# Expert stage: bias-load and bias-ready signals moved onto the `stored` and `y_added` semaphores

A Trainium2 kernel in raw Bass, reviewed for correctness before it was run.

## The reference

~~~python
import numpy as np
import jax
import jax.numpy as jnp
def _softmax(x, axis=-1):
    return jax.nn.softmax(x, axis=axis)
def _gelu(x):
    return jax.nn.gelu(x, approximate=True)
def _silu(x):
    return jax.nn.silu(x)
def _sigmoid(x):
    return jax.nn.sigmoid(x)
def _layernorm(x, axis=-1, eps=1e-05):
    m = jnp.mean(x, axis=axis, keepdims=True)
    v = jnp.var(x, axis=axis, keepdims=True)
    return (x - m) / jnp.sqrt(v + eps)
def _scatter_add(tgt, idx, src, axis=0):
    return tgt.at[idx].add(src)
def _segment_sum(src, seg, n):
    return jax.ops.segment_sum(src, seg, n)
kernel_name = 'mk_lm_tower_d1_tok_ids512_r4_daef56'
def setup_inputs(seed: int=0):
    np.random.seed(seed)
    _w = jnp.asarray
    def _rec_inputs():
        import jax
        import jax.numpy as jnp
        _rk = jax.random.key(seed)
        x = jax.random.randint(jax.random.fold_in(_rk, 1), (16, 256), 0, 24, jnp.int32)
        fside_BS_position = jax.random.uniform(jax.random.fold_in(_rk, 21), (16, 256), jnp.float32, 0.0, 0.999927)
        return (x, fside_BS_position)
    x, fside_BS_position = _rec_inputs()
    def _L0_tok_setup():
        import jax, jax.numpy as jnp
        import numpy as np
        N_CHR = 24
        N_EMB = 128
        DIM = 128
        CHR_JUMP = 2.0
        TOPK = 10
        B, N = (4, 512)
        key = jax.random.key(seed)
        k1, k2, k3 = jax.random.split(key, 3)
        chromosome = jax.random.randint(k1, (B, N), 0, N_CHR, dtype=jnp.int32)
        position = jax.random.uniform(k2, (B, N), dtype=jnp.float32)
        embeddings = jax.random.normal(k3, (N_CHR * N_EMB, DIM), dtype=jnp.float32)
        centers = np.concatenate([np.linspace(0.0, 1.0, N_EMB) + n * CHR_JUMP for n in range(N_CHR)]).astype(np.float32)
        log_variances = jnp.full((N_CHR * N_EMB,), -5.0, dtype=jnp.float32)
        return {'chromosome': chromosome, 'position': position, 'embeddings': embeddings, 'centers': jnp.asarray(centers), 'log_variances': log_variances}
    _L0_tok_all = _L0_tok_setup()
    _L0_tok_in = {k: v for k, v in _L0_tok_all.items() if k in ('embeddings', 'centers', 'log_variances')}
    del _L0_tok_all
    def _L0_attn_setup():
        import jax, jax.numpy as jnp
        import numpy as np
        H, KVH, HD, DN, DR = (8, 2, 64, 32, 32)
        EPS = 1e-06
        ROPE_BASE = 500000.0
        def _rms(x, w):
            return w * (x * jax.lax.rsqrt(jnp.mean(x * x, axis=-1, keepdims=True) + EPS))
        def _rope_tables(T):
            inv_freq = 1.0 / ROPE_BASE ** (np.arange(0, DR, 2, dtype=np.float32) / DR)
            freqs = np.outer(np.arange(T, dtype=np.float32), inv_freq)
            emb = np.concatenate([freqs, freqs], axis=-1)
            return (jnp.asarray(np.cos(emb)), jnp.asarray(np.sin(emb)))
        def _apply_rope(x, cos, sin):
            x1, x2 = jnp.split(x, 2, axis=-1)
            rot = jnp.concatenate([-x2, x1], axis=-1)
            return x * cos[None, None] + rot * sin[None, None]
        key = jax.random.key(seed)
        ks = jax.random.split(key, 10)
        std = 0.02
        mup = (256.0 / 512.0) ** 0.5
        return {'x': jax.random.normal(ks[0], (4, 512, 128), jnp.float32), 'W_DQ': jax.random.normal(ks[1], (128, 64), jnp.float32) * std, 'W_UQ': jax.random.normal(ks[2], (64, H * DN), jnp.float32) * std, 'W_QR': jax.random.normal(ks[3], (64, H * DR), jnp.float32) * std, 'W_DKV': jax.random.normal(ks[4], (128, 128), jnp.float32) * std, 'W_UK': jax.random.normal(ks[5], (128, KVH * DN), jnp.float32) * std, 'W_UV': jax.random.normal(ks[6], (128, KVH * HD), jnp.float32) * std, 'W_KR': jax.random.normal(ks[7], (128, KVH * DR), jnp.float32) * std, 'W_VR': jax.random.normal(ks[8], (128, H * HD), jnp.float32) * std * mup, 'W_O': jax.random.normal(ks[9], (H * HD, 128), jnp.float32) * std * mup, 'q_ln_w': jnp.ones((64,), jnp.float32), 'kv_ln_w': jnp.ones((128,), jnp.float32), 'q_head_norm_w': jnp.ones((HD,), jnp.float32), 'k_head_norm_w': jnp.ones((HD,), jnp.float32)}
    _L0_attn_all = _L0_attn_setup()
    _L0_attn_in = {k: v for k, v in _L0_attn_all.items() if k in ('W_DQ', 'W_UQ', 'W_QR', 'W_DKV', 'W_UK', 'W_UV', 'W_KR', 'W_VR', 'W_O', 'q_ln_w', 'kv_ln_w', 'q_head_norm_w', 'k_head_norm_w')}
    del _L0_attn_all
    def _L0_ffn_setup():
        import jax, jax.numpy as jnp
        import numpy as np
        B, T, DIM = (2, 64, 128)
        E, H, K = (64, 256, 42)
        key = jax.random.key(seed)
        ks = jax.random.split(key, 7)
        s1 = 1.0 / np.sqrt(DIM).astype(np.float32)
        s2 = 1.0 / np.sqrt(H).astype(np.float32)
        return {'x': jax.random.normal(ks[0], (B, T, DIM), jnp.float32), 'w1': jax.random.uniform(ks[1], (E, DIM, H), jnp.float32, -s1, s1), 'b1': jax.random.uniform(ks[2], (E, H), jnp.float32, -s1, s1), 'w2': jax.random.uniform(ks[3], (E, H, DIM), jnp.float32, -s2, s2), 'b2': jax.random.uniform(ks[4], (E, DIM), jnp.float32, -s2, s2), 'router_w': jax.random.uniform(ks[5], (DIM, E), jnp.float32, -s1, s1), 'router_b': jax.random.uniform(ks[6], (E,), jnp.float32, -s1, s1)}
    _L0_ffn_all = _L0_ffn_setup()
    _L0_ffn_in = {k: v for k, v in _L0_ffn_all.items() if k in ('w1', 'b1', 'w2', 'b2', 'router_w', 'router_b')}
    del _L0_ffn_all
    return {'x': x, 'fside_BS_position': fside_BS_position, 'L0_tok_embeddings': _L0_tok_in['embeddings'], 'L0_tok_centers': _L0_tok_in['centers'], 'L0_tok_log_variances': _L0_tok_in['log_variances'], 'L0_attn_W_DQ': _L0_attn_in['W_DQ'], 'L0_attn_W_UQ': _L0_attn_in['W_UQ'], 'L0_attn_W_QR': _L0_attn_in['W_QR'], 'L0_attn_W_DKV': _L0_attn_in['W_DKV'], 'L0_attn_W_UK': _L0_attn_in['W_UK'], 'L0_attn_W_UV': _L0_attn_in['W_UV'], 'L0_attn_W_KR': _L0_attn_in['W_KR'], 'L0_attn_W_VR': _L0_attn_in['W_VR'], 'L0_attn_W_O': _L0_attn_in['W_O'], 'L0_attn_q_ln_w': _L0_attn_in['q_ln_w'], 'L0_attn_kv_ln_w': _L0_attn_in['kv_ln_w'], 'L0_attn_q_head_norm_w': _L0_attn_in['q_head_norm_w'], 'L0_attn_k_head_norm_w': _L0_attn_in['k_head_norm_w'], 'L0_ffn_w1': _L0_ffn_in['w1'], 'L0_ffn_b1': _L0_ffn_in['b1'], 'L0_ffn_w2': _L0_ffn_in['w2'], 'L0_ffn_b2': _L0_ffn_in['b2'], 'L0_ffn_router_w': _L0_ffn_in['router_w'], 'L0_ffn_router_b': _L0_ffn_in['router_b']}
def reference(x, fside_BS_position, L0_tok_embeddings, L0_tok_centers, L0_tok_log_variances, L0_attn_W_DQ, L0_attn_W_UQ, L0_attn_W_QR, L0_attn_W_DKV, L0_attn_W_UK, L0_attn_W_UV, L0_attn_W_KR, L0_attn_W_VR, L0_attn_W_O, L0_attn_q_ln_w, L0_attn_kv_ln_w, L0_attn_q_head_norm_w, L0_attn_k_head_norm_w, L0_ffn_w1, L0_ffn_b1, L0_ffn_w2, L0_ffn_b2, L0_ffn_router_w, L0_ffn_router_b):
    import jax
    import jax.numpy as jnp
    def _L0_tok_ref(chromosome, position, embeddings, centers, log_variances):
        import jax, jax.numpy as jnp
        import numpy as np
        N_CHR = 24
        N_EMB = 128
        DIM = 128
        CHR_JUMP = 2.0
        TOPK = 10
        B, N = (4, 512)
        pos = position + chromosome.astype(position.dtype) * CHR_JUMP
        variances = jnp.exp(log_variances)
        w = jnp.exp(-(pos[..., None] - centers) ** 2 / (2.0 * variances))
        w_top, idx = jax.lax.top_k(w, TOPK)
        w_top = w_top / jnp.sum(w_top, axis=-1, keepdims=True)
        emb = embeddings[idx]
        return jnp.einsum('bnk,bnkd->bnd', w_top, emb)
    def _L0_attn_ref(x, W_DQ, W_UQ, W_QR, W_DKV, W_UK, W_UV, W_KR, W_VR, W_O, q_ln_w, kv_ln_w, q_head_norm_w, k_head_norm_w):
        import jax, jax.numpy as jnp
        import numpy as np
        H, KVH, HD, DN, DR = (8, 2, 64, 32, 32)
        EPS = 1e-06
        ROPE_BASE = 500000.0
        def _rms(x, w):
            return w * (x * jax.lax.rsqrt(jnp.mean(x * x, axis=-1, keepdims=True) + EPS))
        def _rope_tables(T):
            inv_freq = 1.0 / ROPE_BASE ** (np.arange(0, DR, 2, dtype=np.float32) / DR)
            freqs = np.outer(np.arange(T, dtype=np.float32), inv_freq)
            emb = np.concatenate([freqs, freqs], axis=-1)
            return (jnp.asarray(np.cos(emb)), jnp.asarray(np.sin(emb)))
        def _apply_rope(x, cos, sin):
            x1, x2 = jnp.split(x, 2, axis=-1)
            rot = jnp.concatenate([-x2, x1], axis=-1)
            return x * cos[None, None] + rot * sin[None, None]
        B, T, D = x.shape
        cos, sin = _rope_tables(T)
        c_q = _rms(x @ W_DQ, q_ln_w)
        q_nope = (c_q @ W_UQ).reshape(B, T, H, DN).transpose(0, 2, 1, 3)
        q_rope = (c_q @ W_QR).reshape(B, T, H, DR).transpose(0, 2, 1, 3)
        c_kv = _rms(x @ W_DKV, kv_ln_w)
        k_nope = (c_kv @ W_UK).reshape(B, T, KVH, DN).transpose(0, 2, 1, 3)
        v = (c_kv @ W_UV).reshape(B, T, KVH, HD).transpose(0, 2, 1, 3)
        k_rope = (x @ W_KR).reshape(B, T, KVH, DR).transpose(0, 2, 1, 3)
        q_rope = _apply_rope(q_rope, cos, sin)
        k_rope = _apply_rope(k_rope, cos, sin)
        q = jnp.concatenate([q_nope, q_rope], axis=-1)
        k = jnp.concatenate([k_nope, k_rope], axis=-1)
        q = _rms(q, q_head_norm_w)
        k = _rms(k, k_head_norm_w)
        g = H // KVH
        k = jnp.repeat(k, g, axis=1)
        v = jnp.repeat(v, g, axis=1)
        scores = jnp.einsum('bhqd,bhkd->bhqk', q, k) * HD ** (-0.5)
        mask = jnp.tril(jnp.ones((T, T), dtype=bool))
        scores = jnp.where(mask, scores, -jnp.inf)
        attn_w = jax.nn.softmax(scores.astype(jnp.float32), axis=-1).astype(q.dtype)
        attn_out = jnp.einsum('bhqk,bhkd->bhqd', attn_w, v)
        v_res = (x @ W_VR).reshape(B, T, H, HD).transpose(0, 2, 1, 3)
        attn_out = attn_out + v_res
        out = attn_out.transpose(0, 2, 1, 3).reshape(B, T, H * HD)
        return out @ W_O
    def _L0_ffn_ref(x, w1, b1, w2, b2, router_w, router_b):
        import jax, jax.numpy as jnp
        import numpy as np
        B, T, DIM = (2, 64, 128)
        E, H, K = (64, 256, 42)
        Bb, Tt, C = x.shape
        N = Bb * Tt
        logits = x @ router_w + router_b
        probs = jax.nn.softmax(logits, axis=-1)
        top_w, top_idx = jax.lax.top_k(probs, K)
        top_w = jax.nn.softmax(top_w, axis=-1)
        xt = x.reshape(N, C)
        top_w = top_w.reshape(N, K)
        top_idx = top_idx.reshape(N, K)
        comb = jnp.zeros((N, E), x.dtype).at[jnp.arange(N)[:, None], top_idx].set(top_w)
        h = jax.nn.gelu(jnp.einsum('td,edh->teh', xt, w1) + b1, approximate=False)
        y = jnp.einsum('teh,ehd->ted', h, w2) + b2
        out = jnp.einsum('ted,te->td', y, comb)
        return out.reshape(Bb, Tt, C)
    h = _L0_tok_ref(x, fside_BS_position, L0_tok_embeddings, L0_tok_centers, L0_tok_log_variances)
    h = h + _L0_attn_ref(_layernorm(h, axis=-1), L0_attn_W_DQ, L0_attn_W_UQ, L0_attn_W_QR, L0_attn_W_DKV, L0_attn_W_UK, L0_attn_W_UV, L0_attn_W_KR, L0_attn_W_VR, L0_attn_W_O, L0_attn_q_ln_w, L0_attn_kv_ln_w, L0_attn_q_head_norm_w, L0_attn_k_head_norm_w)
    h = h + _L0_ffn_ref(_layernorm(h, axis=-1), L0_ffn_w1, L0_ffn_b1, L0_ffn_w2, L0_ffn_b2, L0_ffn_router_w, L0_ffn_router_b)
    return h
_drawn_inputs = setup_inputs
def setup_inputs(seed=0):
    import zlib
    import numpy as np
    out = dict(_drawn_inputs(seed))
    spreads = {'L0_tok_log_variances': (-5.0, 0.2),
     'L0_attn_q_ln_w': (1.0, 0.6),
     'L0_attn_kv_ln_w': (1.0, 0.6),
     'L0_attn_q_head_norm_w': (1.0, 0.6),
     'L0_attn_k_head_norm_w': (1.0, 0.6)}
    factors = {'L0_ffn_b1': 6.282, 'L0_ffn_b2': 3.278, 'L0_ffn_router_b': 3.076}
    for name, (base, spread) in spreads.items():
        noise = np.random.default_rng([zlib.crc32(name.encode()), seed]).standard_normal(out[name].shape)
        drawn = base * np.exp(spread * noise) if base else spread * noise
        out[name] = jnp.asarray(drawn.astype(out[name].dtype))
    for name, factor in factors.items():
        out[name] = (out[name] * factor).astype(out[name].dtype)
    return out
~~~

## The kernel before

This version passed the check below.

Parts that the change does not touch are left out, as marked.

~~~python
from contextlib import ExitStack
import numpy as np
import concourse.bass as bass
from concourse import mybir
F32 = mybir.dt.float32
F32R = mybir.dt.float32r
I32 = mybir.dt.int32
ACT = mybir.ActivationFunctionType
ALU = mybir.AluOpType
AX = mybir.AxisListType
P = 128
BATCH, SEQ, DIM = 16, 256, 128
TOKENS = BATCH * SEQ
TILES = TOKENS // P
CENTERS = 3072
CHUNKS = CENTERS // P
TOPK = 10
CHR_JUMP = 2.0
HEADS, KV, HD, DN, DR = 8, 2, 64, 32, 32
GROUP = HEADS // KV
LQ, LKV = 64, 128
EXPERTS, HIDDEN, ACTIVE = 64, 256, 42
DROPPED = EXPERTS - ACTIVE
RMS_EPS = 1e-6
LN_EPS = 1e-5
MARK = -3.0e38
MASKED = -1.0e30
GT = 512
SWEEP_TOKENS = 2 * GT
SWEEPS = TOKENS // SWEEP_TOKENS
WRING = 4
C_Q, C_KV, C_KR, C_COLS = 0, LQ, LQ + LKV, LQ + LKV + KV * DR + DIM
C_RES = C_COLS - DIM
NH = HEADS + KV
# ... lines 35 to 54 left out
def lm_tower(nc, tok, pos, emb, centers, logvar, w_dq, w_uq, w_qr, w_dkv, w_uk, w_uv, w_kr, w_vr, w_o,
             q_ln, kv_ln, q_hn, k_hn, w1, b1, w2, b2_rev, router_rev, router_b_rev, rope_cos, rope_sin, out):
    with ExitStack() as whole:
        def keep(name, shape, dt=F32):
            return whole.enter_context(nc.sbuf_tensor(name, shape, dt))
# ... lines 60 to 78 left out
        with ExitStack() as mid:
            qk = mid.enter_context(nc.sbuf_tensor("qk", [P, TILES, HEADS + KV, HD], F32))
            v_all = mid.enter_context(nc.sbuf_tensor("v_all", [P, TILES, KV * HD], F32))
            ss = mid.enter_context(nc.sbuf_tensor("ss", [P, TILES, 2], F32))
            hs = mid.enter_context(nc.sbuf_tensor("hs", [P, TILES, HEADS + KV], F32))
            with ExitStack() as first:
                c_raw = first.enter_context(nc.sbuf_tensor("c_raw", [P, TILES, C_COLS], F32))
# ... lines 86 to 88 left out
        with ExitStack() as last:
            x_hi = last.enter_context(nc.sbuf_tensor("x_hi", [P, TOKENS], F32R))
            x_lo = last.enter_context(nc.sbuf_tensor("x_lo", [P, TOKENS], F32R))
            comb_t = last.enter_context(nc.sbuf_tensor("comb_t", [P, TOKENS], F32R))
            route(nc, h, ident, ones_row, router_rev, router_b_rev, mv, rstd, x_hi, x_lo, comb_t)
            experts(nc, h, ident, pair_ident, x_hi, x_lo, comb_t, w1, b1, w2, b2_rev, out)
def setup(nc, tok, pos, w_dq, w_uq, w_qr, w_dkv, w_uk, w_uv, w_kr, w_vr, w_o, q_ln, kv_ln, q_hn, k_hn,
          rope_cos, rope_sin, ident, pair_ident, ones_row, causal, npos, w_latent, w_q, w_kv, w_out, k_scale,
          cos2, sin2):
    with ExitStack() as ctx:
        def sb(name, shape, dt=F32):
            return ctx.enter_context(nc.sbuf_tensor(name, shape, dt))
        def sem(name):
            return ctx.enter_context(nc.semaphore(name))
# ... lines 103 to 113 left out
        ps_pos = ctx.enter_context(nc.psum_tensor("ps_pos", [P, 512], F32))
        ps_vr = ctx.enter_context(nc.psum_tensor("ps_vr", [P, GROUP, P], F32))
        ps_m = ctx.enter_context(nc.psum_tensor("ps_m", [P, 512], F32))
# ... lines 117 to 209 left out
def embed(nc, emb, centers, logvar, h, ident, npos, mv):
    PARTS = 2
    PC = CHUNKS // PARTS
    with ExitStack() as ctx:
        def sb(name, shape, dt=F32):
            return ctx.enter_context(nc.sbuf_tensor(name, shape, dt))
        def sem(name):
            return ctx.enter_context(nc.semaphore(name))
# ... lines 218 to 230 left out
        ps_t = [ctx.enter_context(nc.psum_tensor(f"ps_t{k}", [P, PC, P], F32)) for k in range(PARTS)]
        ps_h = ctx.enter_context(nc.psum_tensor("ps_h", [P, 2, 512], F32))
# ... lines 233 to 330 left out
def project(nc, h, ident, w_latent, mv, rstd, c_raw, ss):
    with ExitStack() as ctx:
        def sb(name, shape, dt=F32):
            return ctx.enter_context(nc.sbuf_tensor(name, shape, dt))
        def sem(name):
            return ctx.enter_context(nc.semaphore(name))
# ... lines 337 to 341 left out
        ps_x = ctx.enter_context(nc.psum_tensor("ps_x", [P, 2, 512], F32))
        ps_c = ctx.enter_context(nc.psum_tensor("ps_c", [P, 2, 512], F32))
# ... lines 344 to 405 left out
def heads(nc, ident, w_q, w_kv, cos2, sin2, c_raw, ss, qk, v_all, hs):
    with ExitStack() as ctx:
        def sb(name, shape, dt=F32):
            return ctx.enter_context(nc.sbuf_tensor(name, shape, dt))
        def sem(name):
            return ctx.enter_context(nc.semaphore(name))
# ... lines 412 to 419 left out
        ps_ct = ctx.enter_context(nc.psum_tensor("ps_ct", [P, 2, 512], F32))
        ps_q = ctx.enter_context(nc.psum_tensor("ps_q", [P, 2, 512], F32))
        ps_kv = ctx.enter_context(nc.psum_tensor("ps_kv", [P, 2, 512], F32))
# ... lines 423 to 503 left out
def attend(nc, h, ident, causal, w_out, k_scale, qk, v_all, hs, mv):
    UNITS = 2 * BATCH
    with ExitStack() as ctx:
        def sb(name, shape, dt=F32):
            return ctx.enter_context(nc.sbuf_tensor(name, shape, dt))
        def sem(name):
            return ctx.enter_context(nc.semaphore(name))
# ... lines 511 to 524 left out
        ps_s = ctx.enter_context(nc.psum_tensor("ps_s", [P, HEADS, SEQ], F32))
        ps_p = ctx.enter_context(nc.psum_tensor("ps_p", [P, HEADS, P], F32))
        ps_qy = ctx.enter_context(nc.psum_tensor("ps_qy", [P, GROUP, P], F32))
        ps_ko = ctx.enter_context(nc.psum_tensor("ps_ko", [P, GROUP, P], F32))
# ... lines 529 to 544 left out
        y_ready = sem("y_ready")
        y_added = sem("y_added")
        mv_step = sem("mv_step")
        block = ctx.enter_context(nc.Block(name="attend"))
# ... lines 549 to 602 left out
        def _(dve):
# ... lines 604 to 622 left out
            def add_y(u):
                link = chained(dve, mv_step, u * 2)
                dve.wait_ge(y_ready, u + 1)
                dve.tensor_tensor(h[:, u, :], h[:, u, :], ps_qy[:, 0, :], ALU.add).then_inc(y_added, 1)
                hold(dve, y_added, u + 1)
                link(dve.bn_stats(stats[:], h[:, u, :]))
                link(dve.bn_aggr(mvt[:], stats[:]))
# ... lines 630 to 650 left out
        def _(pe):
# ... lines 652 to 658 left out
            def turn_qk(u, r):
                q = r % 2
                pe.wait_ge(qk_normed, u + 1)
                after(pe, y_added, u - 2)
                after(pe, o_copied, u - 2)
                for j in range(GROUP):
# ... lines 665 to 707 left out
            for u in (UNITS - 2, UNITS - 1):
# ... lines 709 to 711 left out
                mix(u, u % 4, blocks_before(u, u))
                after(pe, y_added, u)
                project_out(u)
def route(nc, h, ident, ones_row, router_rev, router_b_rev, mv, rstd, x_hi, x_lo, comb_t):
    with ExitStack() as ctx:
        def sb(name, shape, dt=F32):
            return ctx.enter_context(nc.sbuf_tensor(name, shape, dt))
        def sem(name):
            return ctx.enter_context(nc.semaphore(name))
        rw = sb("rw", [P, EXPERTS])
        rb = sb("rb", [1, EXPERTS])
        shifted = sb("r_shifted", [P, TILES])
        root = sb("r_root", [P, TILES])
        xn = sb("r_xn", [P, 2, DIM])
        x_s = sb("x_s", [P, 2, P])
        neg_max = sb("r_neg_max", [P, 2, 1])
        e1 = sb("e1", [P, 2, EXPERTS])
        s1 = sb("s1", [P, 2, 1])
        r1 = sb("r1", [P, 2, 1])
        neg_r1 = sb("neg_r1", [P, 2, 1])
        neg_p = sb("neg_p", [P, 2, EXPERTS])
        left = sb("left", [P, EXPERTS])
        low = sb("low", [P, 8])
        e2 = sb("e2", [P, 2, EXPERTS])
        top = sb("top", [P, EXPERTS])
        s2 = sb("s2", [P, 1])
        r2 = sb("r2", [P, 1])
        c_hi = sb("c_hi", [P, EXPERTS], F32R)
        c_pair = sb("c_pair", [P, 2, 2 * EXPERTS])
        ps_x = ctx.enter_context(nc.psum_tensor("r_ps_x", [P, 2, 512], F32))
        ps_l = ctx.enter_context(nc.psum_tensor("ps_l", [P, 2, 512], F32))
        ps_c = ctx.enter_context(nc.psum_tensor("r_ps_c", [P, 2, 512], F32))
        loads = sem("r_loads")
        var_eps = sem("r_var_eps")
        rooted = sem("r_rooted")
        rstd_ready = sem("r_rstd_ready")
        normed = sem("r_normed")
        turned = sem("r_turned")
        x_copied = sem("r_x_copied")
        hi_ready = sem("hi_ready")
        x_used = sem("x_used")
        logits = sem("logits")
        max_ready = sem("r_max_ready")
        exp_one = sem("exp_one")
        probs = sem("probs")
        exp_two = sem("exp_two")
        top_step = sem("top_step")
        pair_ready = sem("pair_ready")
        pair_turned = sem("pair_turned")
        pair_copied = sem("pair_copied")
        block = ctx.enter_context(nc.Block(name="route"))
        def cols(t):
            return bass.ds(t * P, P)
        @block.sync
        def _(sp):
            sp.dma_start(rw[:], router_rev).then_inc(loads, 16)
            sp.dma_start(rb[:], router_b_rev.rearrange("(a n) -> a n", a=1)).then_inc(loads, 16)
        @block.scalar
        def _(act):
            act.wait_ge(var_eps, 1)
            act.activation(root[:], shifted[:], ACT.Sqrt).then_inc(rooted, 1)
            def copy_x(t, b):
                act.wait_ge(turned, t + 1)
                after(act, x_used, t - 1)
                act.activation(x_s[:, b, :], ps_x[:, b, 0:P], ACT.Copy).then_inc(x_copied, 1)
                act.activation(x_hi[:, cols(t)], ps_x[:, b, 0:P], ACT.Copy).then_inc(hi_ready, 1)
            def first_exp(t, b):
                act.wait_ge(max_ready, t + 1)
                act.activation(e1[:, b, :], ps_l[:, b, 0:EXPERTS], ACT.Exp, bias=neg_max[:, b, :],
                               accum_out=s1[:, b, :]).then_inc(exp_one, 1)
            def second_exp(t, b):
                act.wait_ge(probs, t + 1)
                act.activation(e2[:, b, :], neg_p[:, b, :], ACT.Exp, bias=neg_r1[:, b, :], scale=-1.0
                               ).then_inc(exp_two, 1)
            def copy_pair(t, b):
                act.wait_ge(pair_turned, t + 1)
                act.activation(comb_t[:, cols(t)], ps_c[:, b, 0:P], ACT.Copy).then_inc(pair_copied, 1)
            def step(t, b):
                copy_x(t, b)
                if not isinstance(t, int) or t >= 2:
                    copy_pair(t - 2, b)
                first_exp(t, b)
                second_exp(t, b)
            in_pairs(act, step, TILES)
            copy_pair(TILES - 2, 0)
            copy_pair(TILES - 1, 1)
        @block.gpsimd
        def _(pool):
            def step(t, b):
                pool.wait_ge(hi_ready, t + 1)
                pool.tensor_tensor(x_lo[:, cols(t)], x_s[:, b, :], x_hi[:, cols(t)].bitcast(F32), ALU.subtract
                                   ).then_inc(x_used, 1)
            in_pairs(pool, step, TILES)
        @block.vector
        def _(dve):
            dve.tensor_scalar(shifted[:], mv[:, :, 1], LN_EPS, None, ALU.add).then_inc(var_eps, 1)
            dve.wait_ge(rooted, 1)
            dve.reciprocal(rstd[:], root[:]).then_inc(rstd_ready, 1)
            dve.wait_ge(rstd_ready, 1)
            def norm(t, b):
                after(dve, turned, t - 1)
                dve.tensor_scalar(xn[:, b, :], h[:, t, :], mv[:, t, 0:1], rstd[:, bass.ds(t, 1)], ALU.subtract,
                                  ALU.mult).then_inc(normed, 1)
            def probabilities(t, b):
                dve.wait_ge(logits, t + 1)
                dve.tensor_reduce(neg_max[:, b, :], ps_l[:, b, 0:EXPERTS], AX.X, ALU.max, negate=True
                                  ).then_inc(max_ready, 1)
                dve.wait_ge(exp_one, t + 1)
            def choose(t, b):
                link = chained(dve, top_step, t * STEPS)
                link(dve.reciprocal(r1[:, b, :], s1[:, b, :]))
                dve.tensor_scalar(neg_r1[:, b, :], r1[:, b, :], -1.0, None, ALU.mult)
                dve.tensor_scalar(neg_p[:, b, :], e1[:, b, :], r1[:, b, :], -1.0, ALU.mult, ALU.mult
                                  ).then_inc(probs, 1)
                hold(dve, probs, t + 1)
                src = neg_p[:, b, :]
                for taken in range(0, DROPPED, 8):
                    link(dve.max(low[:], src))
                    if DROPPED - taken < 8:
                        link(dve.memset(low[:, DROPPED - taken:8], MARK))
                    link(dve.match_replace(left[:], low[:], src, MARK))
                    src = left[:]
                dve.wait_ge(exp_two, t + 1)
                link(dve.scalar_tensor_tensor(out=top[:], in0=left[:], scalar=MARK, in1=e2[:, b, :], op0=ALU.is_gt,
                                              op1=ALU.mult, accum_out=s2[:]))
                link(dve.reciprocal(r2[:], s2[:]))
                link(dve.tensor_scalar(c_hi[:], top[:], r2[:, 0:1], None, ALU.mult))
                after(dve, pair_turned, t - 1)
                dve.tensor_copy(c_pair[:, b, 0:EXPERTS], c_hi[:].bitcast(F32))
                dve.scalar_tensor_tensor(out=c_pair[:, b, EXPERTS:], in0=top[:], scalar=r2[:, 0:1],
                                         in1=c_hi[:].bitcast(F32), op0=ALU.mult, op1=ALU.subtract
                                         ).then_inc(pair_ready, 1)
            STEPS = 1 + 2 * 3 + 1 + 3
            norm(0, 0)
            def step(t, b):
                probabilities(t, b)
                choose(t, b)
            def both(t, b):
                if not isinstance(t, int) or t >= 1:
                    step(t - 1, 1 - b)
            norm(1, 1)
            step(0, 0)
            with dve.Fori(1, TILES // 2) as i:
                for b in range(2):
                    norm(i * 2 + b, b)
                    step(i * 2 + b - 1, 1 - b)
            step(TILES - 1, 1)
        @block.tensor
        def _(pe):
            pe.wait_ge(loads, 32)
            def logit(t, b):
                pe.wait_ge(x_copied, t + 1)
                after(pe, exp_one, t - 1)
                pe.matmul(ps_l[:, b, 0:EXPERTS], x_s[:, b, :], rw[:], start=True, stop=False)
                pe.matmul(ps_l[:, b, 0:EXPERTS], ones_row[:], rb[:], start=False, stop=True).then_inc(logits, 1)
            def turn_pair(t, b):
                pe.wait_ge(pair_ready, t + 1)
                after(pe, pair_copied, t - 1)
                pe.transpose(ps_c[:, b, 0:P], c_pair[:, b, :], ident[:]).then_inc(pair_turned, 1)
            def step(t, r):
                b = r % 2
                pe.wait_ge(normed, t + 1)
                after(pe, hi_ready, t - 1)
                pe.transpose(ps_x[:, b, 0:P], xn[:, b, :], ident[:]).then_inc(turned, 1)
                logit(t, b)
                if not isinstance(t, int) or t >= 2:
                    turn_pair(t - 2, b)
            in_pairs(pe, step, TILES, 4)
            turn_pair(TILES - 2, 0)
            turn_pair(TILES - 1, 1)
def experts(nc, h, ident, pair_ident, x_hi, x_lo, comb_t, w1, b1, w2, b2_rev, out):
    LAG = 4
    STEPS = 2 * EXPERTS
    RING = LAG
    BODY = 2 * WRING
    ROUNDS = EXPERTS // WRING
    HC = HIDDEN // P
    with ExitStack() as ctx:
        def sb(name, shape, dt=F32):
            return ctx.enter_context(nc.sbuf_tensor(name, shape, dt))
        def sem(name):
            return ctx.enter_context(nc.semaphore(name))
        w_raw = sb("w_raw", [P, WRING, 2, HIDDEN])
        w_hi = sb("w_hi", [P, WRING, 2, HIDDEN], F32R)
        w_lo = sb("w_lo", [P, WRING, 2, HIDDEN], F32R)
        sel = sb("sel", [P, WRING, P], F32R)
        b1_rows = sb("b1_rows", [EXPERTS, HIDDEN])
        b1_t = sb("b1_t", [P, HC, EXPERTS])
        b2_raw = sb("b2_raw", [P, DIM])
        b2_hi = sb("b2_hi", [P, DIM], F32R)
        b2_lo = sb("b2_lo", [P, DIM], F32R)
        act_out = sb("act_out", [P, 2, HC, GT])
        scaled = sb("scaled", [P, RING, HC, GT])
        s_hi = sb("s_hi", [P, RING, HC, GT], F32R)
        s_lo = sb("s_lo", [P, RING, HC, GT], F32R)
        y_t = sb("y_t", [P, 2, GT])
        y = sb("y", [P, 2 * GT // P, DIM])
        ps_h = ctx.enter_context(nc.psum_tensor("f_ps_h", [P, 2, HC, GT], F32))
        ps_c = ctx.enter_context(nc.psum_tensor("f_ps_c", [P, 2, GT], F32))
        ps_y = ctx.enter_context(nc.psum_tensor("f_ps_y", [P, 2, GT], F32))
        b_loads = sem("b_loads")
        w_in = [sem(f"w_in{k}") for k in range(WRING)]
        b1_turned = sem("b1_turned")
        b1_ready = sem("b1_ready")
        b2_step = sem("b2_step")
        w_split = sem("w_split")
        hidden = sem("hidden")
        gelu_done = sem("gelu_done")
        scaled_ready = sem("scaled_ready")
        hi_ready = sem("s_hi_ready")
        lo_ready = sem("s_lo_ready")
        summed = sem("summed")
        hi_copied = sem("hi_copied")
        y_copied = sem("y_copied")
        y_turned = sem("y_turned")
        y_added = sem("f_y_added")
        stored = sem("stored")
        block = ctx.enter_context(nc.Block(name="experts"))
        y_tokens = out.rearrange("b s d -> (b s) d").rearrange("(w t p) d -> w p t d", w=SWEEPS, p=P)
        @block.sync
        def _(sp):
            sp.dma_start(b1_rows[:], b1).then_inc(b_loads, 16)
            sp.dma_start(b2_raw[0:EXPERTS, :], b2_rev).then_inc(b_loads, 16)
            sp.dma_start(b2_raw[EXPERTS:P, :], b2_rev).then_inc(b_loads, 16)
            def load(in_sweep, r):
                sp.dma_start(w_raw[:, r, 0, :], w1[in_sweep]).then_inc(w_in[r], 16)
                sp.dma_start(w_raw[:, r, 1, :].rearrange("p (c n) -> p c n", c=HC),
                             w2[in_sweep].rearrange("(c p) n -> p c n", p=P)).then_inc(w_in[r], 16)
            def store(w):
                sp.wait_ge(y_added, w + 1)
                sp.dma_start(y_tokens[w], y[:]).then_inc(stored, 16)
            for r in range(WRING):
                load(r, r)
            with sp.Fori(1, ROUNDS) as i:
                for r in range(WRING):
                    sp.wait_ge(w_split, i * WRING + (r - WRING + 1))
                    load(i * WRING + r, r)
            with sp.Fori(1, SWEEPS) as w:
                with sp.Fori(0, ROUNDS) as i:
                    for r in range(WRING):
                        sp.wait_ge(w_split, w * EXPERTS + i * WRING + (r - WRING + 1))
                        load(i * WRING + r, r)
                store(w - 1)
            store(SWEEPS - 1)
            sp.wait_ge(stored, 16 * SWEEPS)
        @block.gpsimd
        def _(pool):
            def split(e, in_sweep, r, loaded, reuse):
                pool.wait_ge(w_in[r], loaded)
                if reuse:
                    hold(pool, summed, e * 2 - (2 * WRING - 2))
                pool.tensor_copy(w_hi[:, r], w_raw[:, r]).then_inc(hi_copied, 1)
                pool.tensor_copy(sel[:, r, :], pair_ident[:, bass.ds(EXPERTS - 1 - in_sweep, 1)].broadcast_to([P, P]))
                pool.wait_ge(hi_copied, e + 1)
                pool.tensor_tensor(w_lo[:, r], w_raw[:, r], w_hi[:, r].bitcast(F32), ALU.subtract
                                   ).then_inc(w_split, 1)
            for r in range(WRING):
                split(r, r, r, 32, False)
            with pool.Fori(1, ROUNDS) as i:
                for r in range(WRING):
                    split(i * WRING + r, i * WRING + r, r, i * 32 + 32, True)
            with pool.Fori(1, SWEEPS) as w:
                with pool.Fori(0, ROUNDS) as i:
                    for r in range(WRING):
                        split(w * EXPERTS + i * WRING + r, i * WRING + r, r, w * (32 * ROUNDS) + i * 32 + 32, True)
        @block.scalar
        def _(act):
            def gelu(S, e, r):
                hold(act, hidden, S + 1)
                for c in range(HC):
                    last = act.activation(act_out[:, r % 2, c, :], ps_h[:, r % 2, c, :], ACT.Gelu,
                                          bias=b1_t[:, c, bass.ds(e, 1)])
                last.then_inc(gelu_done, 1)
            def high(S, r, reuse):
                act.wait_ge(scaled_ready, S + 1)
                if reuse:
                    act.wait_ge(summed, S - (LAG - 1))
                act.activation(s_hi[:, r % RING], scaled[:, r % RING], ACT.Copy).then_inc(hi_ready, 1)
            act.wait_ge(b1_ready, 1)
            with act.Fori(0, SWEEPS) as w:
                start = w * STEPS
                for r in range(BODY):
                    gelu(start + r, r // 2, r)
                    if r:
                        high(start + (r - 1), r - 1, r - 1 >= LAG)
                with act.Fori(1, STEPS // BODY) as i:
                    for r in range(BODY):
                        gelu(start + i * BODY + r, i * (BODY // 2) + r // 2, r)
                        high(start + i * BODY + (r - 1), (r - 1) % BODY, True)
                high(start + (STEPS - 1), BODY - 1, True)
                act.wait_ge(summed, start + STEPS)
                for g in range(2):
                    act.activation(y_t[:, g, :], ps_y[:, g, :], ACT.Copy).then_inc(y_copied, 1)
        @block.vector
        def _(dve):
            dve.wait_ge(b_loads, 48)
            dve.tensor_copy(b2_hi[:], b2_raw[:]).then_inc(b2_step, 1)
            dve.wait_ge(b2_step, 1)
            dve.tensor_tensor(b2_lo[:], b2_raw[:], b2_hi[:].bitcast(F32), ALU.subtract).then_inc(b2_step, 1)
            dve.wait_ge(b1_turned, 1)
            dve.tensor_copy(b1_t[:], ps_h[:, 0, 0, 0:HC * EXPERTS].rearrange("p (c e) -> p c e", c=HC)
                            ).then_inc(b1_ready, 1)
            def scale(S, r, reuse):
                b = r % 2
                if reuse:
                    dve.wait_ge(lo_ready, S - (RING - 1))
                dve.wait_ge(gelu_done, S + 1)
                dve.tensor_tensor(scaled[:, r % RING], act_out[:, b],
                                  ps_c[:, b, :].unsqueeze(1).broadcast_to([P, HC, GT]), ALU.mult
                                  ).then_inc(scaled_ready, 1)
            def low(S, r):
                dve.wait_ge(hi_ready, S + 1)
                dve.tensor_tensor(s_lo[:, r % RING], scaled[:, r % RING], s_hi[:, r % RING].bitcast(F32), ALU.subtract
                                  ).then_inc(lo_ready, 1)
            with dve.Fori(0, SWEEPS) as w:
                start = w * STEPS
                for r in range(BODY):
                    scale(start + r, r, r >= RING)
                    if r:
                        low(start + (r - 1), r - 1)
                with dve.Fori(1, STEPS // BODY) as i:
                    for r in range(BODY):
                        scale(start + i * BODY + r, r, True)
                        low(start + i * BODY + (r - 1), (r - 1) % BODY)
                low(start + (STEPS - 1), BODY - 1)
                dve.wait_ge(stored, w * 16)
                for g in range(2):
                    dve.wait_ge(y_turned, w * 2 + (g + 1))
                    last = dve.tensor_tensor(y[:, g * GT // P:(g + 1) * GT // P, :],
                                             h[:, bass.ds(w * (2 * GT // P) + g * (GT // P), GT // P), :],
                                             ps_c[:, g, :].rearrange("p (t d) -> p t d", d=DIM), ALU.add)
                last.then_inc(y_added, 1)
        @block.tensor
        def _(pe):
            pe.wait_ge(b_loads, 48)
            for c in range(HC):
                last = pe.transpose(ps_h[:, 0, 0, c * EXPERTS:(c + 1) * EXPERTS], b1_rows[:, c * P:(c + 1) * P],
                                    ident[0:EXPERTS, 0:EXPERTS])
            last.then_inc(b1_turned, 1)
            pe.wait_ge(b2_step, 2)
            pe.wait_ge(b1_ready, 1)
            def tokens(w, g):
                return bass.ds(w * SWEEP_TOKENS + g * GT, GT)
            def first(S, e, w, r, reuse):
                g, k = r % 2, r // 2
                if g == 0:
                    pe.wait_ge(w_split, e + 1)
                if reuse:
                    pe.wait_ge(scaled_ready, S - 1)
                pe.matmul(ps_c[:, g, :], sel[:, k, :], comb_t[:, tokens(w, g)], start=True, stop=True)
                for c in range(HC):
                    at = slice(c * P, (c + 1) * P)
                    pe.matmul(ps_h[:, g, c, :], w_hi[:, k, 0, at], x_hi[:, tokens(w, g)], start=True, stop=False)
                    pe.matmul(ps_h[:, g, c, :], w_hi[:, k, 0, at], x_lo[:, tokens(w, g)], start=False, stop=False)
                    last = pe.matmul(ps_h[:, g, c, :], w_lo[:, k, 0, at], x_hi[:, tokens(w, g)], start=False,
                                     stop=True)
                last.then_inc(hidden, 1)
            def second(S, r, last_step):
                g, k, slot = r % 2, r // 2, r % RING
                pe.wait_ge(lo_ready, S + 1)
                for c in range(HC):
                    at = slice(c * P, (c + 1) * P)
                    pe.matmul(ps_y[:, g, :], w_hi[:, k, 1, at], s_hi[:, slot, c, :], start=False, stop=False)
                    pe.matmul(ps_y[:, g, :], w_hi[:, k, 1, at], s_lo[:, slot, c, :], start=False, stop=False)
                    last = pe.matmul(ps_y[:, g, :], w_lo[:, k, 1, at], s_hi[:, slot, c, :], start=False,
                                     stop=last_step and c == HC - 1)
                last.then_inc(summed, 1)
            with pe.Fori(0, SWEEPS) as w:
                start = w * STEPS
                pe.wait_ge(y_added, w)
                for g in range(2):
                    pe.matmul(ps_y[:, g, :], b2_hi[:], comb_t[:, tokens(w, g)], start=True, stop=False)
                    pe.matmul(ps_y[:, g, :], b2_lo[:], comb_t[:, tokens(w, g)], start=False, stop=False)
                for r in range(BODY):
                    if r >= LAG:
                        second(start + (r - LAG), r - LAG, False)
                    first(start + r, w * EXPERTS + r // 2, w, r, r >= 2)
                with pe.Fori(1, STEPS // BODY) as i:
                    for r in range(BODY):
                        at = start + i * BODY
                        second(at + (r - LAG), (r - LAG) % BODY, False)
                        first(at + r, w * EXPERTS + i * (BODY // 2) + r // 2, w, r, True)
                for r in range(LAG):
                    second(start + (STEPS - LAG + r), BODY - LAG + r, r >= LAG - 2)
                for g in range(2):
                    pe.wait_ge(y_copied, w * 2 + (g + 1))
                    for t in range(GT // P):
                        last = pe.transpose(ps_c[:, g, t * P:(t + 1) * P], y_t[:, g, t * P:(t + 1) * P], ident[:])
                    last.then_inc(y_turned, 1)
_OUTS = [((BATCH, SEQ, DIM), "float32")]
def kernel(**inputs):
    import concourse.bacc as _bacc
    from concourse.bass_utils import run_bass_kernel_spmd as _run
    half = DR // 2
    inv_freq = 1.0 / 500000.0 ** (np.arange(0, DR, 2, dtype=np.float32) / DR)
    freqs = np.outer(np.arange(SEQ, dtype=np.float32), inv_freq)
    cos, sin = np.cos(freqs).astype(np.float32), np.sin(freqs).astype(np.float32)
    laid = {
        "tok": inputs["x"],
        "pos": inputs["fside_BS_position"],
        "emb": inputs["L0_tok_embeddings"],
        "centers": inputs["L0_tok_centers"],
        "logvar": inputs["L0_tok_log_variances"],
    }
    for name in ("W_DQ", "W_UQ", "W_QR", "W_DKV", "W_UK", "W_UV", "W_KR", "W_VR", "W_O", "q_ln_w", "kv_ln_w",
                 "q_head_norm_w", "k_head_norm_w"):
        laid[name.lower()] = inputs["L0_attn_" + name]
    laid["w1"] = inputs["L0_ffn_w1"]
    laid["b1"] = inputs["L0_ffn_b1"]
    laid["w2"] = inputs["L0_ffn_w2"]
    laid["b2_rev"] = np.asarray(inputs["L0_ffn_b2"])[::-1]
    laid["router_rev"] = np.asarray(inputs["L0_ffn_router_w"])[:, ::-1]
    laid["router_b_rev"] = np.asarray(inputs["L0_ffn_router_b"])[::-1]
    laid["rope_cos"] = cos
    laid["rope_sin"] = np.stack([-sin, sin])
    nc = _bacc.Bacc("TRN2", target_bir_lowering=False, num_devices=1)
    arrays, args = {}, []
    for name, value in laid.items():
        a = np.ascontiguousarray(value)
        arrays[f"in_{name}"] = a
        args.append(nc.dram_tensor(f"in_{name}", a.shape, mybir.dt.from_np(a.dtype), kind="ExternalInput").ap())
    out = nc.dram_tensor("out_0", _OUTS[0][0], F32, kind="ExternalOutput").ap()
    lm_tower(nc, *args, out)
    r = _run(nc, [arrays], core_ids=[0])
    return r.results[0]["out_0"]
~~~

## The change

The change removes one semaphore from the expert stage and regroups the start-up signals. The load of `b1_rows` now counts as the first 16 on `stored`, and the copy of the transposed bias into `b1_t` counts as the first increment of `y_added`. Every later wait on those two semaphores is raised by one unit, and `b_loads` is left covering only the two halves of `b2_raw`. One wait at the head of each PE sweep then covers both the finished bias copy and the previous sweep's output add.

~~~diff
--- before.py
+++ after.py
@@ -911,9 +911,8 @@
         ps_y = ctx.enter_context(nc.psum_tensor("f_ps_y", [P, 2, GT], F32))
         b_loads = sem("b_loads")
         w_in = [sem(f"w_in{k}") for k in range(WRING)]
         b1_turned = sem("b1_turned")
-        b1_ready = sem("b1_ready")
         b2_step = sem("b2_step")
         w_split = sem("w_split")
         hidden = sem("hidden")
         gelu_done = sem("gelu_done")
@@ -929,17 +928,17 @@
         block = ctx.enter_context(nc.Block(name="experts"))
         y_tokens = out.rearrange("b s d -> (b s) d").rearrange("(w t p) d -> w p t d", w=SWEEPS, p=P)
         @block.sync
         def _(sp):
-            sp.dma_start(b1_rows[:], b1).then_inc(b_loads, 16)
+            sp.dma_start(b1_rows[:], b1).then_inc(stored, 16)
             sp.dma_start(b2_raw[0:EXPERTS, :], b2_rev).then_inc(b_loads, 16)
             sp.dma_start(b2_raw[EXPERTS:P, :], b2_rev).then_inc(b_loads, 16)
             def load(in_sweep, r):
                 sp.dma_start(w_raw[:, r, 0, :], w1[in_sweep]).then_inc(w_in[r], 16)
                 sp.dma_start(w_raw[:, r, 1, :].rearrange("p (c n) -> p c n", c=HC),
                              w2[in_sweep].rearrange("(c p) n -> p c n", p=P)).then_inc(w_in[r], 16)
             def store(w):
-                sp.wait_ge(y_added, w + 1)
+                sp.wait_ge(y_added, w + 2)
                 sp.dma_start(y_tokens[w], y[:]).then_inc(stored, 16)
             for r in range(WRING):
                 load(r, r)
             with sp.Fori(1, ROUNDS) as i:
@@ -952,9 +951,9 @@
                         sp.wait_ge(w_split, w * EXPERTS + i * WRING + (r - WRING + 1))
                         load(i * WRING + r, r)
                 store(w - 1)
             store(SWEEPS - 1)
-            sp.wait_ge(stored, 16 * SWEEPS)
+            sp.wait_ge(stored, 16 * (SWEEPS + 1))
         @block.gpsimd
         def _(pool):
             def split(e, in_sweep, r, loaded, reuse):
                 pool.wait_ge(w_in[r], loaded)
@@ -986,9 +985,9 @@
                 act.wait_ge(scaled_ready, S + 1)
                 if reuse:
                     act.wait_ge(summed, S - (LAG - 1))
                 act.activation(s_hi[:, r % RING], scaled[:, r % RING], ACT.Copy).then_inc(hi_ready, 1)
-            act.wait_ge(b1_ready, 1)
+            act.wait_ge(y_added, 1)
             with act.Fori(0, SWEEPS) as w:
                 start = w * STEPS
                 for r in range(BODY):
                     gelu(start + r, r // 2, r)
@@ -1003,15 +1002,15 @@
                 for g in range(2):
                     act.activation(y_t[:, g, :], ps_y[:, g, :], ACT.Copy).then_inc(y_copied, 1)
         @block.vector
         def _(dve):
-            dve.wait_ge(b_loads, 48)
+            dve.wait_ge(b_loads, 32)
             dve.tensor_copy(b2_hi[:], b2_raw[:]).then_inc(b2_step, 1)
             dve.wait_ge(b2_step, 1)
             dve.tensor_tensor(b2_lo[:], b2_raw[:], b2_hi[:].bitcast(F32), ALU.subtract).then_inc(b2_step, 1)
             dve.wait_ge(b1_turned, 1)
             dve.tensor_copy(b1_t[:], ps_h[:, 0, 0, 0:HC * EXPERTS].rearrange("p (c e) -> p c e", c=HC)
-                            ).then_inc(b1_ready, 1)
+                            ).then_inc(y_added, 1)
             def scale(S, r, reuse):
                 b = r % 2
                 if reuse:
                     dve.wait_ge(lo_ready, S - (RING - 1))
@@ -1033,24 +1032,23 @@
                     for r in range(BODY):
                         scale(start + i * BODY + r, r, True)
                         low(start + i * BODY + (r - 1), (r - 1) % BODY)
                 low(start + (STEPS - 1), BODY - 1)
-                dve.wait_ge(stored, w * 16)
+                dve.wait_ge(stored, w * 16 + 16)
                 for g in range(2):
                     dve.wait_ge(y_turned, w * 2 + (g + 1))
                     last = dve.tensor_tensor(y[:, g * GT // P:(g + 1) * GT // P, :],
                                              h[:, bass.ds(w * (2 * GT // P) + g * (GT // P), GT // P), :],
                                              ps_c[:, g, :].rearrange("p (t d) -> p t d", d=DIM), ALU.add)
                 last.then_inc(y_added, 1)
         @block.tensor
         def _(pe):
-            pe.wait_ge(b_loads, 48)
+            pe.wait_ge(stored, 16)
             for c in range(HC):
                 last = pe.transpose(ps_h[:, 0, 0, c * EXPERTS:(c + 1) * EXPERTS], b1_rows[:, c * P:(c + 1) * P],
                                     ident[0:EXPERTS, 0:EXPERTS])
             last.then_inc(b1_turned, 1)
             pe.wait_ge(b2_step, 2)
-            pe.wait_ge(b1_ready, 1)
             def tokens(w, g):
                 return bass.ds(w * SWEEP_TOKENS + g * GT, GT)
             def first(S, e, w, r, reuse):
                 g, k = r % 2, r // 2
@@ -1077,9 +1075,9 @@
                                      stop=last_step and c == HC - 1)
                 last.then_inc(summed, 1)
             with pe.Fori(0, SWEEPS) as w:
                 start = w * STEPS
-                pe.wait_ge(y_added, w)
+                pe.wait_ge(y_added, w + 1)
                 for g in range(2):
                     pe.matmul(ps_y[:, g, :], b2_hi[:], comb_t[:, tokens(w, g)], start=True, stop=False)
                     pe.matmul(ps_y[:, g, :], b2_lo[:], comb_t[:, tokens(w, g)], start=False, stop=False)
                 for r in range(BODY):
~~~

## The check

The check is the build for the chip, then a run in the instruction-level simulator with its race detector on. The run must end, and the outputs must be finite and agree with the reference within bounds. The ways it can end:

A. it passes
B. a data race: two accesses to the same memory (SBUF, PSUM or DRAM) that nothing orders, a PSUM bank conflict among them
C. a semaphore race: a wait that different increments can meet, or an increment or clear that is not ordered with a wait and can change what the wait sees
D. deadlock or hang: instructions wait on each other for ever, whether the build finds the cycle, the simulator stops, or the run times out
E. NaN or inf turns up in an output or on the way
F. wrong values: finite, but they differ from the reference by more than the check allows
G. a read of memory that was never written or still holds another tile's data, or an access out of bounds
H. the build refuses the kernel: no space, an operand or instruction that the hardware rules do not allow, or a check of the builder such as low-precision accumulation
I. the chip stops the program with an error

## The review, before the run

**Highest risk: `stored` now counts a load and four stores.**
- The increments are 16 from `sp.dma_start(b1_rows[:], b1)` and 16 from each of four stores. The final wait is `16 * (SWEEPS + 1)` = 80, which matches.
- PE waits for 16 before it transposes `b1_rows`. If a store could be in flight with the load, increments from both could meet that wait.
- They cannot overlap. `store(0)` waits for `y_added >= 2`, and the second `y_added` comes from DVE after `y_turned`. PE raises `y_turned` long after its own `pe.wait_ge(stored, 16)`.
- The load is therefore complete, and PE's wait passed, before the first store is issued. The Trainium skill's DMA page warns about two DMAs in flight on one semaphore; that condition does not arise.

**DVE reuse of `y`.**
- `dve.wait_ge(stored, w * 16 + 16)` asks for 16, 32, 48, 64 over the four sweeps. That is the load plus `w` finished stores, so store `w-1` has read `y` before it is overwritten.
- At each wait the next store is still blocked, because it needs the `y_added` that this DVE trip has yet to give. No later increment can satisfy the wait early.

**`y_added`: one from the `b1_t` copy, then one per sweep, all from DVE (5 in total).**
- ACT waits for 1 before reading `b1_t`. The second increment needs ACT's own gelus and `y_copied`, so only the bias copy can meet this wait.
- PE waits for `w + 1`: 1, 2, 3, 4. At `w = 0` this replaces the deleted `pe.wait_ge(b1_ready, 1)` and stands before any `first`. The first matmul into `ps_h[:, 0, 0]` therefore follows the DVE read of the transposed bias there.
- At `w >= 1` it still covers DVE's read of `ps_c` for sweep `w-1`, before `sel` matmuls overwrite those banks.
- SP's `store(w)` waits for `w + 2`: 2, 3, 4, 5. The call `store(w - 1)` inside the loop gives `w + 1`. An unshifted wait would have stored `y` a sweep early; this one is shifted.
- DVE cannot run ahead of SP's wait: its next increment needs the store that SP has yet to issue.
- The bias-copy increment precedes the sweep-0 increment by a full chain: ACT's wait on it, `gelu_done`, then DVE. The two are ordered by more than queue position.

**`b_loads`.** Two DMAs remain and DVE waits for their sum, 32, before reading all of `b2_raw`. DVE never reads `b1_rows`. PE reads `b2_hi` and `b2_lo` only after `b2_step >= 2`, so losing its old wait for 48 costs nothing.

**Deadlock.**
- Start-up runs: `b1` load, PE transposes, `b1_turned`, DVE copy, `y_added` = 1, then ACT and PE enter their loops.
- DVE reaches the copy after the `b2` split, which needs only the `b2` loads.
- At a sweep's end DVE waits for store `w-1`. SP issues that store after the sweep's weight loads, whose `w_split` waits do not depend on DVE's final add. This is the earlier structure with every count shifted alike.

**Names and build.** All four former uses of `b1_ready` are gone (the declaration, the DVE increment and the ACT and PE waits), so no undefined name remains. Both semaphores are declared before the block. Expressions such as `w * 16 + 16` have forms already used, for example `i * 32 + 32`. One semaphore fewer cannot exhaust the pool.

**Untouched.** Tile shapes, PSUM banks, the F32R hi/lo splits, the accumulation flags on `ps_y` and the weight ring are the same as in the version that passed. Numerics cannot move.

**Least trust:** `pe.wait_ge(stored, 16)`, a wait on a semaphore shared between a load and later stores. It is closed by the chain PE, `y_turned`, DVE, `y_added`, SP.

Chances: A 93%, B 1.5%, C 3%, D 1%, E 0.2%, F 0.5%, G 0.3%, H 0.4%, I 0.1%.
Forecast: A.

## The result

The version passed the check.

## Which parts matter

Each of these was run through the same check:

- the change without its part at lines 933 to 941 (from `sp.dma_start(b1_rows[:], b1).then_inc(b_loads, 16)`) of the kernel before: failed with a semaphore race ("SemaphoreRace: DVE (I-3345) waits for semaphore $181 b_loads >= 32, which can be met by SP (I-2748) (incremented it to 16), SP (I-2749) (incremented it to 32) and also by SP (I-2749) (incremented it to 32), SP (I-2750) (incremented it to 48): on hardware the wait may pass after either.")

## Why

The change holds because each moved increment finishes its work before the next increment on the same semaphore can start, and every later wait rises by exactly one unit.

**`b_loads`.** It now counts two DMAs, the halves of `b2_raw`. DVE waits for their whole sum with `dve.wait_ge(b_loads, 32)`.

The run with the part at lines 933 to 941 left out shows why the load line and the 32 belong together. There `sp.dma_start(b1_rows[:], b1).then_inc(b_loads, 16)` stays, so three DMAs of 16 meet a wait for 32. The tool reports a wait "which can be met by" different pairs of increments: the `b1` load with the first `b2` half, or the two `b2` halves. With the first pair, DVE may read `b2_raw[EXPERTS:P, :]` before its load lands.

**`stored`.** Its increments are the `b1` load and four stores, 5 × 16 = 80, which matches `16 * (SWEEPS + 1)`.
- PE's `pe.wait_ge(stored, 16)` can be met only by the load. `store(0)` needs `y_added >= 2`, which follows PE's own `y_turned`.
- At sweep `w` DVE waits for `w * 16 + 16`: the load and stores 0 to `w-1`. `store(w)` needs the `y_added` increment that DVE gives after this wait, so no two stores are in flight together.
- Had DVE's wait stayed `w * 16`, the load alone would meet the wait for 16 at `w = 1`, and the write of `y` would be unordered with `store(0)` (not run).
- Had the last wait stayed 64, the load and three stores would meet it and the last store would go unawaited (not run).

**`y_added`.** The bias copy gives 1 and the four sweeps bring it to 5, all from DVE.
- ACT waits for 1 before it reads `b1_t`.
- PE waits for `w + 1`, that is 1 to 4. At `w = 0` this orders DVE's read of `ps_h[:, 0, 0]` before the first `w_hi` matmul there. Later it orders DVE's read of `ps_c` before the next `sel` matmul. With `w` kept, both orders would be lost (not run).
- SP waits for `w + 2`, that is 2 to 5.

**The store wait, by reading.** The shift to `w + 2` is decisive for the last store. The earlier stores come after a sweep's weight loads. For sweep 1 the last load needs `w_split >= 124`, so the split with running index `e` = 123 has finished. Its `hold(pool, summed, e * 2 - (2 * WRING - 2))` asks for 240, if `hold` is a wait as its use suggests. One sweep gives 128, so PE is already in sweep 1 and past `y_added >= 2`.

`store(SWEEPS - 1)` follows `store(2)` with no loads between. With `w + 1` it would pass on 4, before sweep 3's add. It could then read an old `y`, or one being overwritten, and share `stored` with `store(2)` while DVE waits for 64 (not run).

**Not settled.** The part left out contains both the load line and the store wait, and the tool stopped at `b_loads`. No run isolates the store shift, the PE shift, the DVE shift or the final count.

## On a chip

No run on a chip is shown, so the pass leaves timing and the chip's own results open. The Trainium skill's DMA page says a DMA's engines finish independently and that two DMAs in flight on one semaphore can satisfy a wait early; the code avoids this on `stored` by its ordering chain and on `b_loads` by waiting for the full sum.

## The review in hindsight

The forecast was right. The deciding step was to write out the increments of each shared semaphore and show that a later increment cannot exist while an earlier wait is open: `store(0)` needs the second `y_added`, which follows PE's `pe.wait_ge(stored, 16)`. The line on `b_loads`, "Two DMAs remain and DVE waits for their sum, 32", names the very property whose loss the run with a part left out reported as a semaphore race.

One sentence is too broad: "An unshifted wait would have stored `y` a sweep early". Stores 0 to 2 are also held back by SP's place in the code, after loads whose `w_split` waits, with `hold` read as a wait, already imply that PE is in the next sweep. Only `store(SWEEPS - 1)`, which follows another store directly, depends on the shift in that way. This does not change the conclusion.

## What to carry to other kernels

When one of several increments is moved off a semaphore, lower its wait in the same edit so that it still equals the full sum; a wait for part of the sum can be met by the wrong increments, as the run with a part left out showed. When the increment joins another semaphore, list every increment and every wait there with its number, and show that each wait can be met by only one set of increments, for example because no later increment can be in flight while an earlier wait is open. The skill's DMA page gives the reason: transfers that share a semaphore in flight can fill each other's count.
